# Graph network: two aggregation layers, dual MLP branches, merge and layer normalisation

A Trainium2 kernel in raw Bass, and a series of changes to it. Each change is traced through the code, then its result is given.

The kernel sweeps a 4096 by 4096 adjacency three times in eight panels of 512, each loaded by SP as eight slots of the SBUF buffer `ring`. In each sweep TensorE accumulates panel products in PSUM, while ScalarE, VectorE and, in the first two sweeps, GpSimd finish the previous panel: edge scaling, layer sums, LayerNorm, residuals. The first sweep also counts zero and large entries into `nz` and `sg`, from which, with the column sums, a flag decides whether a general version of that sweep runs. The last sweep stores its result from ScalarE's queue. Explicit semaphores order every hand-over between engines, and the class `Steps` counts dependent instructions on VectorE and GpSimd so that `settle` can wait for them.

## The inputs

The reference program's inputs, by name, type and shape:

~~~text
x: float32 [4096, 128]
adj: float32 [4096, 4096]
L0_gnn_W_in1: float32 [128, 256]
L0_gnn_b_in1: float32 [256]
L0_gnn_W_out1: float32 [256, 256]
L0_gnn_b_out1: float32 [256]
L0_gnn_W_self1: float32 [128, 256]
L0_gnn_b_self1: float32 [256]
L0_gnn_g1: float32 [256]
L0_gnn_be1: float32 [256]
L0_gnn_W_in2: float32 [256, 128]
L0_gnn_b_in2: float32 [128]
L0_gnn_W_out2: float32 [128, 128]
L0_gnn_b_out2: float32 [128]
L0_gnn_W_self2: float32 [256, 128]
L0_gnn_b_self2: float32 [128]
L0_gnn_g2: float32 [128]
L0_gnn_be2: float32 [128]
L1_gnn_x2: float32 [4096, 128]
L1_gnn_eps1: float32 [1]
L1_gnn_eps2: float32 [1]
L1_gnn_W1: float32 [3, 128, 128]
L1_gnn_b1: float32 [3, 128]
L1_gnn_W2: float32 [3, 128, 128]
L1_gnn_b2: float32 [3, 128]
L1_gnn_Wm: float32 [128, 256]
L1_gnn_bm: float32 [128]
~~~

## The kernel

This version passes the check below. Parts that the changes do not touch are left out, as marked.

~~~python
from contextlib import ExitStack
from types import SimpleNamespace
import concourse.bass as bass
from concourse import mybir
FP32 = mybir.dt.float32
F32R = mybir.dt.float32r
I32 = mybir.dt.int32
I8 = mybir.dt.int8
U8 = mybir.dt.uint8
ALU = mybir.AluOpType
ACT = mybir.ActivationFunctionType
AX = mybir.AxisListType
N = 4096
D = 128
H = 256
P = 128
PANEL = 512
PANELS = N // PANEL
SLOTS = 8
BLK = PANEL // P
CHUNKS = N // P
SLOTW = BLK * PANEL
THRESH = 1e-06
EPS = 1e-08
LN_EPS = 1e-05
BIG = 2.0 ** -7
CS_LIMIT = 0.99 * BIG / THRESH
RSQRT_SEED = float(0x5F3759DF)
ACT_ZERO_SLOTS = (0, 2, 4, 6, 7)
DVE_ZERO_SLOTS = tuple(q for q in range(SLOTS) if q not in ACT_ZERO_SLOTS)
class Steps:
    def __init__(self, eng, sem):
        self.eng, self.sem, self.base, self.n = eng, sem, 0, 0
    def did(self, ins):
        ins.then_inc(self.sem, 1)
        self.n += 1
    def settle(self):
        self.eng.wait_ge(self.sem, self.base + self.n)
    def enter(self, base):
        self.base, self.n = base, 0
def panel_loop(eng, steps, per_panel, body):
    body(0, 0)
    before = steps.n if steps else 0
    assert not steps or steps.base == 0
    with eng.Fori(0, (PANELS - 2) // 2) as pair:
        for k in range(2):
            p = pair * 2 + (1 + k)
            if steps:
                steps.enter(pair * (2 * per_panel) + (before + k * per_panel))
            body(p, (1 + k) % 2)
            assert not steps or steps.n == per_panel, (steps.n, per_panel)
    if steps:
        steps.enter(before + (PANELS - 2) * per_panel)
    body(PANELS - 1, (PANELS - 1) % 2)
def gnn_program(nc, x, adj, W_in1, b_in1, W_out1, b_out1, W_self1, b_self1, g1, be1,
# ... lines 56 to 58 left out
    with ctx:
        def sb(name, shape, dt=FP32, where=ctx):
            return where.enter_context(nc.sbuf_tensor(name, shape, dt))
        def sem(name):
            return ctx.enter_context(nc.semaphore(name))
        masked_dram = nc.dram_tensor("masked_adj", [N, N], FP32, kind="Internal").ap()
        cs_dram = nc.dram_tensor("column_sums", [N], FP32, kind="Internal").ap()
        ring = sb("ring", [P, SLOTS, SLOTW])
        vh = sb("vh", [P, CHUNKS, D], F32R)
        vl = sb("vl", [P, CHUNKS, D], F32R)
# ... lines 69 to 71 left out
        xts = sb("xts", [P, PANEL])
        xp = sb("xp", [P, 2, BLK, D])
        ident = sb("ident", [P, P])
        ones = sb("ones", [P, P])
        w1t = sb("w1t", [P, 3, D])
        w2t = sb("w2t", [P, 3, D])
        wmt = sb("wmt", [P, 2, D])
        g2B = sb("g2B", [P, D])
        be2B = sb("be2B", [P, D])
        bmB = sb("bmB", [P, D])
        bcol = sb("bcol", [P, 2, 3])
        scl = sb("scl", [P, 2])
        s_all = sb("s_all", [P, CHUNKS])
        cs_all = sb("cs_all", [P, CHUNKS])
        s4 = sb("s4", [P, BLK])
        bnst = sb("bnst", [P, BLK, 6])
        mv = sb("mv", [P, BLK, 2])
        ln = sb("ln", [P, 5, BLK])
        spare = sb("spare", [P, 1])
        flag_i = sb("flag_i", [P, 1], I32)
        only1 = ExitStack()
        xs = sb("xs", [P, CHUNKS, D], where=only1)
        acc = sb("acc", [P, SLOTW], where=only1)
        accf = sb("accf", [P, PANEL], where=only1)
        junk_a = sb("junk_a", [P, SLOTW], I8, where=only1)
        junk_b = sb("junk_b", [P, SLOTW], I8, where=only1)
        junk_d = sb("junk_d", [P, SLOTW], U8, where=only1)
        t1 = sb("t1", [P, BLK, H], where=only1)
        hT = sb("hT", [P, 2, PANEL], where=only1)
        diag = sb("diag", [P, BLK, P], where=only1)
        wA = sb("wA", [P, 2, H], where=only1)
        wB = sb("wB", [P, 2, H], where=only1)
        bw1B = sb("bw1B", [P, H], where=only1)
        bs1B = sb("bs1B", [P, H], where=only1)
        g1B = sb("g1B", [P, H], where=only1)
        be1B = sb("be1B", [P, H], where=only1)
        bb2B = sb("bb2B", [P, D], where=only1)
        bo2B = sb("bo2B", [P, D], where=only1)
        st = sb("st", [P, 2, 3, BLK], where=only1)
        ed = sb("ed", [P, 6, BLK], where=only1)
        nz = sb("nz", [P, PANELS * SLOTS], where=only1)
        sg = sb("sg", [P, PANELS * SLOTS], where=only1)
        fl = sb("fl", [P, 4], where=only1)
        nbig = sb("nbig", [P, 1], where=only1)
        crow = sb("crow", [CHUNKS, P], where=only1)
        bincol = sb("bincol", [P, 3], where=only1)
        only1.close()
        only23 = ExitStack()
        ctx.enter_context(only23)
# ... lines 121 to 124 left out
        ps = ctx.enter_context(nc.psum_tensor("ps", [P, 8, PANEL], FP32))
        stage = ring[:, SLOTS - 2:SLOTS, :].rearrange("p s n -> p (s n)")
        st_in1 = stage[:, 0:256]
        st_out1 = stage[:, 256:768].rearrange("p (c n) -> p c n", c=2)
# ... lines 129 to 138 left out
        SMALL, T = 2, (3, 4, 5, 6)
        def T2(i):
            return ps[:, T[i], :]
        weights_in = sem("weights_in")
        consts_in = sem("consts_in")
        x_in = sem("x_in")
        const_ready = sem("const_ready")
        setup_t = sem("setup_t")
        setup_c = sem("setup_c")
# ... lines 148 to 155 left out
        def pass1_sems(tag):
            names = ("slot_pe", "slot_act", "slot_dve", "folded", "sums_out", "edge_ready", "u_done", "xp_used",
                     "u_copied", "xt_copied", "p12_done", "t1_ready", "z_ready", "stats_ready", "normed",
                     "h_ready", "ht_done", "ht_copied", "w2_done", "v_done", "dve_step", "pool_step")
            return SimpleNamespace(**{n: sem(f"{n}_{tag}") for n in names})
        S1 = pass1_sems("a")
        S1.loaded, S1.xp_in = loaded, xp_in
        SG = pass1_sems("g")
# ... lines 164 to 209 left out
        def column_panel(src, p, q):
            return src.rearrange("(q b r) c -> r q b c", b=BLK, r=P)[:, q, :, bass.ds(p * PANEL, PANEL)]
        def row_panel(p, q):
            return adj[:, q * PANEL:(q + 1) * PANEL].rearrange("(k r) c -> r k c", r=P)[:, bass.ds(p * BLK, BLK), :]
        def blocks(t, p):
            return t[:, bass.ds(p * BLK, BLK)]
        def blocks3(t, p):
            return t[:, bass.ds(p * BLK, BLK), :]
        def one_block(t, p, b):
            return t[:, bass.ds(p * BLK + b, 1), :].rearrange("p o d -> p (o d)")
        def slot_view(q):
            return ring[:, q, :].rearrange("p (b c) -> p b c", b=BLK)
        def sp_pass1(sp, S, src, first_from):
            def panel(p, par):
                for q in range(SLOTS):
                    if first_from is not None and isinstance(p, int) and p == 0:
                        if q >= SLOTS - 2:
                            sp.wait_ge(setup_done, 1)
                    elif not (isinstance(p, int) and p == 0):
                        sp.wait_ge(S.slot_pe, p * SLOTS + (q + 1 - SLOTS))
                        sp.wait_ge(S.slot_act, p * SLOTS + (q + 1 - SLOTS))
                        sp.wait_ge(S.slot_dve, p * SLOTS + (q + 1 - SLOTS))
                    sp.dma_start(slot_view(q), column_panel(src, p, q)).then_inc(S.loaded[q], 16)
                    if q == 2:
                        if not (isinstance(p, int) and p == 0):
                            sp.wait_ge(S.xp_used, p - 1)
                        sp.dma_start(xp[:, par], blocks3(rows_of, p)).then_inc(S.xp_in[par], 16)
            panel_loop(sp, None, 0, panel)
        def sp_pass2(sp, src):
            def panel(p, par):
                for q in range(SLOTS):
                    if isinstance(p, int) and p == 0:
                        sp.wait_ge(S1.slot_pe, (PANELS - 1) * SLOTS + q + 1)
                        sp.wait_ge(S1.slot_act, (PANELS - 1) * SLOTS + q + 1)
                        sp.wait_ge(S1.slot_dve, (PANELS - 1) * SLOTS + q + 1)
                    else:
                        sp.wait_ge(hi2, p * (2 * SLOTS) + (2 * q + 2 - 2 * SLOTS))
                        sp.wait_ge(lo2, p * (2 * SLOTS) + (2 * q + 2 - 2 * SLOTS))
                    sp.dma_start(slot_view(q), column_panel(src, p, q)).then_inc(loaded[q], 16)
                if isinstance(p, int) and p < 2:
                    sp.wait_ge(S1.xp_used, PANELS - 1 + p)
                else:
                    sp.wait_ge(S1.xp_used, PANELS)
                    sp.wait_ge(res2, p - 1)
                sp.dma_start(xp[:, par], blocks3(rows_of, p)).then_inc(xp_in[par], 16)
            panel_loop(sp, None, 0, panel)
        def sp_x2(sp, p):
            sp.wait_ge(self_used, p + 1)
            sp.dma_start(self2[:, BLK * p:BLK * p + BLK, :], x2_rows[:, BLK * p:BLK * p + BLK, :]).then_inc(x2_in[p], 16)
        def sp_pass3(sp):
            def panel(p, par):
                for q in range(SLOTS):
                    if isinstance(p, int) and p == 0:
                        sp.wait_ge(hi2, (PANELS - 1) * 2 * SLOTS + 2 * q + 2)
                        sp.wait_ge(lo2, (PANELS - 1) * 2 * SLOTS + 2 * q + 2)
                    else:
                        sp.wait_ge(tr_done, p * CHUNKS + (BLK * (q + 1) - CHUNKS))
                    sp.dma_start(slot_view(q), row_panel(p, q)).then_inc(loaded[q], 16)
                if isinstance(p, int) and p == 0:
                    for k in range(PANELS):
                        sp_x2(sp, k)
            panel_loop(sp, None, 0, panel)
        def pe_pass1(pe, S):
            def stage_sums(r):
                pe.wait_ge(S.folded, r + 1)
                for b in range(BLK):
                    last = pe.matmul(ps[:, SMALL, b:b + 1], accf[:, b * P:(b + 1) * P], ones[:, 0:1],
                                     start=True, stop=True)
                last.then_inc(S.sums_out, 1)
# ... lines 279 to 299 left out
            def stage_hT(r):
                pe.wait_ge(S.h_ready, r + 1)
                for c in range(2):
                    for b in range(BLK):
                        last = pe.transpose(ps[:, T[c], b * P:(b + 1) * P], z[:, b, c * P:(c + 1) * P], ident[:, :])
                    last.then_inc(S.ht_done, 1)
            def stage_layer2(r):
                pe.wait_ge(S.ht_copied, r * 2 + 2)
                for b in range(BLK):
                    for c in range(2):
                        last = pe.matmul(ps[:, T[2 + b // 2], (b % 2) * H:(b % 2) * H + H],
                                         hT[:, c, b * P:(b + 1) * P], wB[:, c, :], start=(c == 0), stop=(c == 1))
                last.then_inc(S.w2_done, 1)
            def panel(p, par):
                after = {}
                if not (isinstance(p, int) and p == 0):
                    r, rp = p - 1, 1 - par
                    after = {0: lambda: stage_sums(r), 1: lambda: stage_own(r, rp), 2: lambda: stage_layer1(r),
                             4: lambda: stage_hT(r), 6: lambda: stage_layer2(r)}
                for q in range(SLOTS):
                    pe.wait_ge(S.loaded[q], (p + 1) * 16)
                    if q == 0 and not (isinstance(p, int) and p < 2):
                        pe.wait_ge(S.u_copied, p - 1)
                    for b in range(BLK):
                        k = BLK * q + b
                        last = pe.matmul(ps[:, par, :], xs[:, k, :], ring[:, q, b * PANEL:(b + 1) * PANEL],
                                         start=(k == 0), stop=False, skip_group_check=True)
                    last.then_inc(S.slot_pe, 1)
                    if q in after:
                        after[q]()
            panel_loop(pe, None, 0, panel)
            r = PANELS - 1
            stage_sums(r)
            stage_own(r, 1)
            stage_layer1(r)
            stage_hT(r)
            stage_layer2(r)
        def xp_count(r, par):
            if isinstance(r, int):
                return 16 * (r // 2 + 1)
            return (r - par) * 8 + 16
        def act_pass1(act, S, detect):
            def count_slot(p, q):
                act.wait_ge(S.loaded[q], (p + 1) * 16)
                col = p * SLOTS + q
                if detect:
                    if not (isinstance(p, int) and p == 0 and q == 0):
                        act.wait_ge(S.slot_act, p * SLOTS + q)
                    ins = act.activation(junk_a[:, :], ring[:, q, :], ACT.Sign, bias=nbig[:, :],
                                         accum_out=sg[:, bass.ds(col, 1)])
                    if q in ACT_ZERO_SLOTS:
                        ins = act.activation(junk_b[:, :], ring[:, q, :], ACT.Exp, scale=-2.0 ** 100,
                                             accum_out=nz[:, bass.ds(col, 1)])
                    ins.then_inc(S.slot_act, 1)
                else:
                    act.sem_inc(S.slot_act, 1)
            def copies(r, rp):
                act.wait_ge(S.u_done, r + 1)
                act.activation(uts[:, :], ps[:, rp, :], ACT.Copy).then_inc(S.u_copied, 1)
                act.wait_ge(S.xp_used, r + 1)
                act.activation(xts[:, :], T2(0), ACT.Copy).then_inc(S.xt_copied, 1)
            def normalise(r):
                act.wait_ge(S.stats_ready, r + 1)
                for b in range(BLK):
                    last = act.activation(z[:, b, :], z[:, b, :], ACT.Identity, scale=ln[:, 3, b:b + 1],
                                          bias=ln[:, 4, b:b + 1])
                last.then_inc(S.normed, 1)
            def relus(r):
                for c in range(2):
                    act.wait_ge(S.ht_done, r * 2 + (c + 1))
                    if c == 0 and not (isinstance(r, int) and r == 0):
                        act.wait_ge(S.w2_done, r)
                    act.activation(hT[:, c, :], T2(c), ACT.Relu).then_inc(S.ht_copied, 1)
            def panel(p, par):
                post = not (isinstance(p, int) and p == 0)
                for q in range(SLOTS):
                    count_slot(p, q)
                    if post and q == 1:
                        copies(p - 1, 1 - par)
                    if post and q == 3:
                        normalise(p - 1)
                    if post and q == 5:
                        relus(p - 1)
            panel_loop(act, None, 0, panel)
            r = PANELS - 1
            copies(r, 1)
            normalise(r)
            relus(r)
        def pool_pass1(pool, S):
            steps = Steps(pool, S.pool_step)
            def post(r, rp):
                pool.wait_ge(S.edge_ready, r + 1)
                if not (isinstance(r, int) and r == 0):
                    pool.wait_ge(S.z_ready, r)
                steps.did(pool.tensor_tensor(t1[:, :, :], bw1B[:, :].unsqueeze(1).to_broadcast([P, BLK, H]),
                                             st[:, rp, 2, :].unsqueeze(2).to_broadcast([P, BLK, H]), ALU.mult))
                steps.settle()
                pool.tensor_tensor(t1[:, :, :], t1[:, :, :], bs1B[:, :].unsqueeze(1).to_broadcast([P, BLK, H]),
                                   ALU.add).then_inc(S.t1_ready, 1)
                pool.wait_ge(S.normed, r + 1)
                steps.did(pool.tensor_tensor(z[:, :, :], z[:, :, :],
                                             g1B[:, :].unsqueeze(1).to_broadcast([P, BLK, H]), ALU.mult))
                steps.settle()
                pool.tensor_tensor(z[:, :, :], z[:, :, :], be1B[:, :].unsqueeze(1).to_broadcast([P, BLK, H]),
                                   ALU.add).then_inc(S.h_ready, 1)
            def panel(p, par):
                if not (isinstance(p, int) and p == 0):
                    post(p - 1, 1 - par)
            panel_loop(pool, steps, 2, panel)
            post(PANELS - 1, 1)
        def rsqrt_steps(steps, dve):
            v, half, y, t = ln[:, 0, :], ln[:, 1, :], ln[:, 3, :], ln[:, 2, :]
            steps.did(dve.tensor_scalar(v, mv[:, :, 1], LN_EPS, None, ALU.add))
            steps.settle()
            steps.did(dve.tensor_scalar(half.bitcast(I32), v.bitcast(I32), 1, None, ALU.arith_shift_right))
            steps.settle()
            steps.did(dve.tensor_scalar(y.bitcast(I32), half.bitcast(I32), -1.0, RSQRT_SEED, ALU.mult, ALU.add))
            steps.settle()
            for _ in range(4):
                steps.did(dve.tensor_tensor(t, y, y, ALU.mult))
                steps.settle()
                steps.did(dve.scalar_tensor_tensor(t, t, -0.5, v, ALU.mult, ALU.mult))
                steps.settle()
                steps.did(dve.scalar_tensor_tensor(y, t, 1.5, y, ALU.add, ALU.mult))
                steps.settle()
            return dve.scalar_tensor_tensor(ln[:, 4, :], mv[:, :, 0], -1.0, y, ALU.mult, ALU.mult)
        def ln_stats(steps, dve, rows):
            for b in range(BLK):
                steps.did(dve.bn_stats(bnst[:, b, :], rows(b)))
            steps.settle()
            dve.memset(spare[:, :], 0.0)
            for b in range(BLK):
                steps.did(dve.bn_aggr(mv[:, b, :], bnst[:, b, :]))
            steps.settle()
            return rsqrt_steps(steps, dve)
        def dve_pass1(dve, S, detect, per_panel):
            steps = Steps(dve, S.dve_step)
            def slot(p, q):
                dve.wait_ge(S.loaded[q], (p + 1) * 16)
                if detect and q in DVE_ZERO_SLOTS:
                    if not (isinstance(p, int) and p == 0 and q <= 1):
                        dve.wait_ge(S.slot_dve, p * SLOTS + (q if q > 1 else 0))
                    dve.tensor_scalar(junk_d[:, :], ring[:, q, :], 0.0, None, ALU.is_equal, ALU.add,
                                      accum_out=nz[:, bass.ds(p * SLOTS + q, 1)])
                if q == 1:
                    if not (isinstance(p, int) and p == 0):
                        dve.wait_ge(S.folded, p)
                    dve.tensor_tensor(acc[:, :], ring[:, 0, :], ring[:, 1, :], ALU.add).then_inc(S.slot_dve, 2)
                elif q > 1:
                    dve.wait_ge(S.slot_dve, p * SLOTS + q)
                    dve.tensor_tensor(acc[:, :], acc[:, :], ring[:, q, :], ALU.add).then_inc(S.slot_dve, 1)
            def fold(p):
                dve.wait_ge(S.slot_dve, p * SLOTS + SLOTS)
                steps.did(dve.tensor_tensor(acc[:, 0:2 * PANEL], acc[:, 0:2 * PANEL], acc[:, 2 * PANEL:], ALU.add))
                steps.settle()
                dve.tensor_tensor(accf[:, :], acc[:, 0:PANEL], acc[:, PANEL:2 * PANEL], ALU.add).then_inc(S.folded, 1)
            def edge(r, rp):
                cs, e, w = ps[:, SMALL, 0:BLK], ed, st[:, rp]
                dve.wait_ge(S.sums_out, r + 1)
                if detect:
                    steps.did(dve.tensor_copy(blocks(cs_all, r), cs))
                    steps.did(dve.tensor_scalar(e[:, 0, :], cs, EPS, None, ALU.add))
                else:
                    steps.did(dve.tensor_scalar(e[:, 1, :], cs, 0.0, None, ALU.add))
                    steps.did(dve.tensor_scalar(e[:, 0, :], blocks(cs_all, r), EPS, None, ALU.add))
                steps.did(dve.tensor_scalar(e[:, 2, :], cs, 0.0, None, ALU.not_equal))
                steps.settle()
                steps.did(dve.reciprocal(e[:, 1, :], e[:, 0, :]))
                steps.did(dve.tensor_scalar(w[:, 1, :], e[:, 2, :], -1.0, 1.0, ALU.mult, ALU.add))
                steps.settle()
                steps.did(dve.tensor_tensor(e[:, 3, :], cs, e[:, 1, :], ALU.mult))
                for b in range(BLK):
                    steps.did(dve.tensor_scalar(diag[:, b, :], ident[:, :], w[:, 1, b:b + 1], None, ALU.mult))
                steps.settle()
                steps.did(dve.tensor_scalar(e[:, 0, :], e[:, 3, :], EPS, None, ALU.add))
                steps.settle()
                steps.did(dve.reciprocal(e[:, 4, :], e[:, 0, :]))
                steps.settle()
                steps.did(dve.tensor_tensor(e[:, 5, :], e[:, 4, :], e[:, 2, :], ALU.mult))
                steps.settle()
                steps.did(dve.tensor_tensor(e[:, 1, :], e[:, 1, :], e[:, 5, :], ALU.mult))
                steps.did(dve.tensor_tensor(e[:, 3, :], e[:, 3, :], e[:, 5, :], ALU.mult))
                steps.settle()
                steps.did(dve.tensor_tensor(w[:, 0, :], e[:, 1, :], w[:, 1, :], ALU.add))
                steps.did(dve.tensor_tensor(w[:, 2, :], e[:, 3, :], w[:, 1, :], ALU.add))
                steps.settle()
                dve.tensor_copy(blocks(s_all, r), w[:, 0, :]).then_inc(S.edge_ready, 1)
            def layer1(r, rp):
                dve.wait_ge(S.t1_ready, r + 1)
                if not (isinstance(r, int) and r == 0):
                    dve.wait_ge(S.v_done, r)
                    dve.wait_ge(S.ht_done, r * 2)
                for b in range(BLK):
                    dve.wait_ge(S.p12_done, r * BLK + (b + 1))
                    steps.did(dve.scalar_tensor_tensor(z[:, b, :], ps[:, T[b], 0:H], st[:, rp, 0, b:b + 1],
                                                       t1[:, b, :], ALU.mult, ALU.add))
                steps.settle()
                for b in range(BLK):
                    ins = dve.tensor_tensor(z[:, b, :], z[:, b, :], ps[:, T[b], H:2 * H], ALU.add)
                    steps.did(ins)
                steps.settle()
                dve.sem_inc(S.z_ready, 1)
                ln_stats(steps, dve, lambda b: z[:, b, :]).then_inc(S.stats_ready, 1)
            def layer2(r, rp):
                dve.wait_ge(S.w2_done, r + 1)
                v, t = z[:, :, 0:D], z[:, :, D:2 * D]
# ... lines 506 to 521 left out
                dve.sem_inc(S.v_done, 1)
            def panel(p, par):
                post = not (isinstance(p, int) and p == 0)
                if post:
                    r, rp = p - 1, 1 - par
                for q in range(SLOTS):
                    slot(p, q)
                    if post and q == 1:
                        edge(r, rp)
                    if post and q == 3:
                        layer1(r, rp)
                if post:
                    dve.wait_ge(S.sums_out, p)
                fold(p)
                if post:
                    layer2(r, rp)
# ... lines 538 to 543 left out
        def general_gate(eng, gate):
            eng.drain().then_inc(gate, 1)
            eng.wait_ge(gate, 5)
# ... lines 547 to 591 left out
        def pe_general(pe):
            general_gate(pe, gen_enter)
            pe.transpose(ps[0:CHUNKS, T[0], 0:P], cs_all[:, :], ident[:, :]).then_inc(gen_cs_t, 1)
            pe_pass1(pe, SG)
            general_gate(pe, gen_leave)
        def act_general(act):
            general_gate(act, gen_enter)
            act.wait_ge(gen_cs_t, 1)
            act.activation(crow[:, :], ps[0:CHUNKS, T[0], 0:P], ACT.Copy).then_inc(gen_cs_row, 1)
            act_pass1(act, SG, False)
            general_gate(act, gen_leave)
        def pool_general(pool):
            general_gate(pool, gen_enter)
            pool_pass1(pool, SG)
            general_gate(pool, gen_leave)
        def general(eng, path):
            eng.wait_ge(flag_ready, 1)
            flag = eng.value_load(flag_i[0:1, 0:1], min_val=0, max_val=1)
            with eng.If(flag > 0):
                path(eng)
        PER_DVE1, PER_DVE1G, PER_DVE2, PER_DVE3 = 59, 59, 54, 26
        HALF = SLOTW // 2
        def half_of(t, h):
            k = h % 4
            return t[:, 2 * k:2 * k + 2, :].rearrange("p a n -> p (a n)")
        def split_waits(eng, p, h):
            if isinstance(p, int) and p == 0:
                if h >= 4:
                    eng.wait_ge(used2, h - 3)
            else:
                eng.wait_ge(used2, p * (2 * SLOTS) + (h - 3))
        def act_pass2(act):
            act.wait_ge(S1.v_done, PANELS)
            def half(p, h):
                if h % 2 == 0:
                    act.wait_ge(loaded[h // 2], (p + (PANELS + 1)) * 16)
                split_waits(act, p, h)
                act.activation(half_of(mh, h), ring[:, h // 2, (h % 2) * HALF:(h % 2 + 1) * HALF],
                               ACT.Copy).then_inc(hi2, 1)
            def post_a(r, rp):
                act.wait_ge(used2, r * (2 * SLOTS) + 2 * SLOTS)
                act.activation(uts[:, :], ps[:, rp, :], ACT.Copy).then_inc(y_copied, 1)
            def norm(r, which, dst):
                act.wait_ge(stats2, r * 2 + (which + 1))
                for b in range(BLK):
                    last = act.activation(dst(b), z[:, b, 0:D], ACT.Identity, scale=ln[:, 3, b:b + 1],
                                          bias=ln[:, 4, b:b + 1])
                last.then_inc(normed2, 1)
            def panel(p, par):
                post = not (isinstance(p, int) and p == 0)
                for h in range(2 * SLOTS):
                    half(p, h)
                    if post and h == 1:
                        post_a(p - 1, 1 - par)
                    if post and h == 7:
                        norm(p - 1, 0, lambda b: z[:, b, D:2 * D])
                    if post and h == 13:
                        norm(p - 1, 1, lambda b: z[:, b, D:2 * D])
# ... lines 650 to 653 left out
            norm(r, 1, lambda b: z[:, b, D:2 * D])
        def pool_pass2(pool):
            steps = Steps(pool, pool_step2)
            def post(r):
                pool.wait_ge(normed2, r * 2 + 1)
                steps.did(pool.tensor_tensor(z[:, :, D:2 * D], z[:, :, D:2 * D],
                                             g2B[:, :].unsqueeze(1).to_broadcast([P, BLK, D]), ALU.mult))
                steps.settle()
                pool.tensor_tensor(z[:, :, D:2 * D], z[:, :, D:2 * D],
                                   be2B[:, :].unsqueeze(1).to_broadcast([P, BLK, D]), ALU.add).then_inc(affine2, 1)
            def panel(p, par):
                if not (isinstance(p, int) and p == 0):
                    post(p - 1)
            panel_loop(pool, steps, 1, panel)
            post(PANELS - 1)
        def dve_pass2(dve):
# ... lines 670 to 677 left out
            def layer(r):
# ... lines 679 to 687 left out
                ln_stats(steps, dve, lambda b: z[:, b, 0:D]).then_inc(stats2, 1)
            def residual(r, rp):
                dve.wait_ge(affine2, r + 1)
                dve.wait_ge(xp_in[rp], xp2_count(r, rp))
                steps.did(dve.scalar_tensor_tensor(z[:, :, 0:D], z[:, :, D:2 * D], 0.0, xp[:, rp], ALU.max, ALU.add))
                steps.settle()
                dve.sem_inc(res2, 1)
                ln_stats(steps, dve, lambda b: z[:, b, 0:D]).then_inc(stats2, 1)
            def split_x1(r):
# ... lines 697 to 702 left out
                dve.sem_inc(x1_done, 1)
            def panel(p, par):
                post = not (isinstance(p, int) and p == 0)
                for h in range(2 * SLOTS):
                    half(p, h)
                    if post and h == 5:
                        layer(p - 1)
                    if post and h == 11:
                        residual(p - 1, 1 - par)
                if post:
                    split_x1(p - 1)
# ... lines 714 to 718 left out
        def xp2_count(r, par):
            if isinstance(r, int):
                return 16 * (PANELS // 2 + r // 2 + 1)
            return (r - par) * 8 + (16 + 8 * PANELS)
        def pe_pass2(pe):
            def stage(r):
# ... lines 725 to 729 left out
                last.then_inc(yt_done, 1)
            def panel(p, par):
                post = not (isinstance(p, int) and p == 0)
                for h in range(2 * SLOTS):
                    pe.wait_ge(hi2, p * (2 * SLOTS) + (h + 1))
                    if h == 0:
                        if isinstance(p, int) and p < 2:
                            pe.wait_ge(S1.u_copied, PANELS)
                        else:
                            pe.wait_ge(y_copied, p - 1)
                    for a in range(2):
                        k = 2 * h + a
                        m = mh[:, 2 * (h % 4) + a, :]
                        pe.matmul(ps[:, par, :], vh[:, k, :], m, start=(k == 0), stop=False)
                        pe.matmul(ps[:, par, :], vl[:, k, :], m, start=False, stop=False)
                    pe.wait_ge(lo2, p * (2 * SLOTS) + (h + 1))
                    for a in range(2):
                        k = 2 * h + a
                        last = pe.matmul(ps[:, par, :], vh[:, k, :], ml[:, 2 * (h % 4) + a, :], start=False,
                                         stop=(k == CHUNKS - 1))
                    last.then_inc(used2, 1)
                    if post and h == 3:
                        stage(p - 1)
# ... lines 753 to 756 left out
        def pe_pass3(pe):
# ... lines 758 to 785 left out
            def mlp(r, layer):
                if layer == 0:
                    pe.wait_ge(a_copied, r * 2 + 2)
                    if not (isinstance(r, int) and r == 0):
                        pe.wait_ge(z3_ready, r)
                else:
                    pe.wait_ge(relu_done, r * 6 + 2 * layer)
                for g, (w, src) in enumerate(((w1t, uts), (w2t, xts))):
                    last = pe.matmul(ps[:, M3[g], :], w[:, layer, :], src[:, :], start=True, stop=True)
                    last.then_inc(mlp_done, 1)
            def merge(r):
                pe.wait_ge(relu_done, r * 6 + 6)
                for b in range(BLK):
                    pe.matmul(ps[:, M3[0], b * P:(b + 1) * P], uts[:, b * P:(b + 1) * P], wmt[:, 0, :],
                              start=True, stop=False, skip_group_check=True)
                    last = pe.matmul(ps[:, M3[0], b * P:(b + 1) * P], xts[:, b * P:(b + 1) * P], wmt[:, 1, :],
                                     start=False, stop=True, skip_group_check=True)
                last.then_inc(merged, 1)
            pe.wait_ge(x1_done, PANELS)
            pe.wait_ge(x2_hi, PANELS)
            pe.wait_ge(x2_lo, PANELS)
            def panel(p, par):
                post = not (isinstance(p, int) and p == 0)
                if not (isinstance(p, int) and p < 2):
                    pe.wait_ge(a_copied, p * 2 - 2)
                if isinstance(p, int) and p == 0:
                    transposes(p, 0)
                for k in range(CHUNKS):
                    if k + 1 < CHUNKS:
                        transposes(p, k + 1)
                    elif not (isinstance(p, int) and p == PANELS - 1):
                        transposes(p + 1, 0)
                    products(p, par, k)
                    if post and k in (3, 7, 11):
                        mlp(p - 1, (k - 3) // 4)
                    if post and k == 15:
                        merge(p - 1)
            panel_loop(pe, None, 0, panel)
            r = PANELS - 1
            for layer in range(3):
                mlp(r, layer)
            merge(r)
        def act_x2(act):
            for k in range(PANELS):
                act.wait_ge(used2, (PANELS - 1) * 2 * SLOTS + 2 * k + 2)
                act.wait_ge(x2_in[k], 16)
                act.activation(vh[:, BLK * k:BLK * k + BLK, :], self2[:, BLK * k:BLK * k + BLK, :],
                               ACT.Copy).then_inc(x2_hi, 1)
        def dve_x2(dve):
            for k in range(PANELS):
                dve.wait_ge(x2_in[k], 16)
                dve.wait_ge(x2_hi, k + 1)
                dve.tensor_tensor(vl[:, BLK * k:BLK * k + BLK, :], self2[:, BLK * k:BLK * k + BLK, :],
                                  vh[:, BLK * k:BLK * k + BLK, :].bitcast(FP32), ALU.subtract).then_inc(x2_lo, 1)
        def buffer_free(eng, p, k):
            if isinstance(p, int) and p == 0:
                if k >= 8:
                    eng.wait_ge(used3, k - 7)
                else:
                    eng.wait_ge(used2, PANELS * 2 * SLOTS)
            else:
                eng.wait_ge(used3, p * CHUNKS + (k - 7))
        def act_pass3(act):
            act_x2(act)
            def chunk(p, k):
                act.wait_ge(tr_done, p * CHUNKS + (k + 1))
                buffer_free(act, p, k)
                act.activation(mh[:, k % 8, :], ps[:, TR[k % 2], :], ACT.Copy).then_inc(hi3, 1)
            def copies(r, rp):
                act.wait_ge(used3, r * CHUNKS + CHUNKS)
                if not (isinstance(r, int) and r == 0):
                    act.wait_ge(merged, r)
                for g, dst in enumerate((uts, xts)):
                    act.activation(dst[:, :], ps[:, A3[rp][g], :], ACT.Copy, scale=scl[:, g:g + 1]) \
                        .then_inc(a_copied, 1)
            def relus(r, layer):
                for g, dst in enumerate((uts, xts)):
                    act.wait_ge(mlp_done, r * 6 + (2 * layer + 2))
                    act.activation(dst[:, :], ps[:, M3[g], :], ACT.Relu, bias=bcol[:, g, layer:layer + 1]) \
                        .then_inc(relu_done, 1)
            def norm(r, rp):
                act.wait_ge(stats3, r + 1)
                for b in range(BLK):
                    last = act.activation(z[:, b, D:2 * D], z[:, b, 0:D], ACT.Identity, scale=ln[:, 3, b:b + 1],
                                          bias=ln[:, 4, b:b + 1])
                last.then_inc(normed3, 1)
                act.wait_ge(normed3, r + 1)
                act.dma_start(blocks3(out_rows, r), z[:, :, D:2 * D]).then_inc(stored, 16)
            def panel(p, par):
                post = not (isinstance(p, int) and p == 0)
                for k in range(CHUNKS):
                    chunk(p, k)
                    if post and k == 0:
                        copies(p - 1, 1 - par)
                    if post and k in (4, 8, 12):
                        relus(p - 1, (k - 4) // 4)
                    if post and k == 24:
                        norm(p - 1, 1 - par)
            panel_loop(act, None, 0, panel)
            r = PANELS - 1
            copies(r, 1)
            for layer in range(3):
                relus(r, layer)
            norm(r, 1)
            act.wait_ge(stored, 16 * PANELS)
        def dve_pass3(dve):
            dve_x2(dve)
            steps = Steps(dve, dve_step3)
            def chunk(p, k):
                buffer_free(dve, p, k)
                dve.wait_ge(hi3, p * CHUNKS + (k + 1))
                dve.tensor_tensor(ml[:, k % 8, :], ps[:, TR[k % 2], :], mh[:, k % 8, :].bitcast(FP32),
                                  ALU.subtract).then_inc(lo3, 1)
            def residual(r, rp):
                if not (isinstance(r, int) and r == 0):
                    dve.wait_ge(normed3, r)
                zz = z[:, :, 0:D]
                steps.did(dve.tensor_tensor(zz, blocks3(x1h, r).bitcast(FP32), blocks3(x1l, r).bitcast(FP32), ALU.add))
                steps.settle()
                steps.did(dve.tensor_tensor(zz, zz, bmB[:, :].unsqueeze(1).to_broadcast([P, BLK, D]), ALU.add))
                steps.settle()
                dve.wait_ge(merged, r + 1)
                steps.did(dve.tensor_tensor(zz, zz, ps[:, M3[0], :].rearrange("p (b d) -> p b d", b=BLK), ALU.add))
                steps.settle()
                dve.sem_inc(z3_ready, 1)
                if not (isinstance(r, int) and r == 0):
                    dve.wait_ge(stored, r * 16)
                ln_stats(steps, dve, lambda b: z[:, b, 0:D]).then_inc(stats3, 1)
            def panel(p, par):
                post = not (isinstance(p, int) and p == 0)
                for k in range(CHUNKS):
                    chunk(p, k)
                    if post and k == 18:
                        residual(p - 1, 1 - par)
            panel_loop(dve, steps, PER_DVE3, panel)
            residual(PANELS - 1, 1)
        block = ctx.enter_context(nc.Block())
        @block.sync
        def _(sp):
            sp.dma_start(st_in1, W_in1).then_inc(weights_in, 16)
            sp.dma_start(st_out1, W_out1.rearrange("(c k) n -> k c n", c=2)).then_inc(weights_in, 16)
            sp.dma_start(st_in2, W_in2.rearrange("(c k) n -> k c n", c=2)).then_inc(weights_in, 16)
            sp.dma_start(st_out2, W_out2).then_inc(weights_in, 16)
            sp.dma_start(st_w1, W1.rearrange("l o i -> o l i")).then_inc(weights_in, 16)
            sp.dma_start(st_w2, W2.rearrange("l o i -> o l i")).then_inc(weights_in, 16)
# ... lines 931 to 941 left out
        @block.gpsimd
        def _(pool):
            pool.memset(ident[:, :], 0.0).then_inc(const_ready, 1)
            pool.memset(ones[:, :], 1.0).then_inc(const_ready, 1)
            pool.memset(nbig[:, :], -BIG).then_inc(const_ready, 1)
            pool.wait_ge(const_ready, 3)
            pool.affine_select(out=ident[:, :], in_=ident[:, :], compare_op=ALU.not_equal, fill=1.0, base=0,
                               pattern=[[-1, P]], channel_multiplier=1).then_inc(const_ready, 1)
            pool_pass1(pool, S1)
            general(pool, pool_general)
            pool_pass2(pool)
        @block.scalar
        def _(act):
# ... lines 955 to 984 left out
        def _(pe):
            pe.wait_ge(const_ready, 4)
            pe.wait_ge(weights_in, 16 * 7)
            for c in range(2):
# ... lines 989 to 1011 left out
        def _(dve):
            dve.wait_ge(const_ready, 4)
            dve.wait_ge(consts_in, 16 * 17)
            for k in range(3):
# ... lines 1016 to 1027 left out
            steps = dve_pass1(dve, S1, True, PER_DVE1)
            dve.wait_ge(S1.slot_act, PANELS * SLOTS)
            dve.scalar_tensor_tensor(sg[:, :], nz[:, :], 2.0, sg[:, :], ALU.mult, ALU.add, accum_out=fl[:, 0:1])
            dve.reduce_max(fl[:, 1:2], cs_all[:, :], AX.X)
# ... lines 1032 to 1036 left out
            dve.wait_ge(bad_summed, 1)
            dve.tensor_scalar(flag_i[:, :], ps[:, SMALL, 8:9], 1.0, None, ALU.min).then_inc(flag_ready, 1)
            general(dve, dve_general)
            dve_pass2(dve)
            dve_pass3(dve)
_INS = ['x', 'adj'] + ['L0_gnn_' + n for n in ('W_in1', 'b_in1', 'W_out1', 'b_out1', 'W_self1', 'b_self1', 'g1', 'be1',
                                               'W_in2', 'b_in2', 'W_out2', 'b_out2', 'W_self2', 'b_self2', 'g2', 'be2')] \
    + ['L1_gnn_' + n for n in ('x2', 'eps1', 'eps2', 'W1', 'b1', 'W2', 'b2', 'Wm', 'bm')]
_OUTS = [((N, D), 'float32')]
def kernel(**inputs):
# ... lines 1047 to 1052 left out
    for name in _INS:
        a = _np.ascontiguousarray(inputs[name])
        arrays[f"in_{name}_dram"] = a
        args.append(nc.dram_tensor(f"in_{name}_dram", a.shape, _mybir.dt.from_np(a.dtype), kind="ExternalInput").ap())
    for i, (shape, dtype) in enumerate(_OUTS):
        dt = _mybir.dt.from_np(_np.dtype(dtype))
        args.append(nc.dram_tensor(f"out_{i}_dram", shape, dt, kind="ExternalOutput").ap())
# ... lines 1060 to 1064 left out
~~~

## The check

Each version is built for the chip and then run in the instruction-level simulator with its race detector on. The run must end, and the outputs must be finite and agree with the reference within bounds. A version can fail by a data race (a PSUM bank conflict among them), a semaphore race, a deadlock, NaN or inf, wrong values, a read of memory that it has not written, or a refusal by the build. The simulator fills memory that was never written with NaN and refuses most reads of bytes that still belong to an earlier tile.

## Change 1, to the kernel above

~~~diff
--- before.py
+++ after.py
@@ -87,14 +87,12 @@
         bnst = sb("bnst", [P, BLK, 6])
         mv = sb("mv", [P, BLK, 2])
         ln = sb("ln", [P, 5, BLK])
-        spare = sb("spare", [P, 1])
         flag_i = sb("flag_i", [P, 1], I32)
         only1 = ExitStack()
         xs = sb("xs", [P, CHUNKS, D], where=only1)
         acc = sb("acc", [P, SLOTW], where=only1)
         accf = sb("accf", [P, PANEL], where=only1)
         junk_a = sb("junk_a", [P, SLOTW], I8, where=only1)
-        junk_b = sb("junk_b", [P, SLOTW], I8, where=only1)
         junk_d = sb("junk_d", [P, SLOTW], U8, where=only1)
         t1 = sb("t1", [P, BLK, H], where=only1)
         hT = sb("hT", [P, 2, PANEL], where=only1)
@@ -342,13 +340,12 @@
             def count_slot(p, q):
                 act.wait_ge(S.loaded[q], (p + 1) * 16)
                 col = p * SLOTS + q
+                ops = []
                 if detect:
-                    if not (isinstance(p, int) and p == 0 and q == 0):
-                        act.wait_ge(S.slot_act, p * SLOTS + q)
                     ins = act.activation(junk_a[:, :], ring[:, q, :], ACT.Sign, bias=nbig[:, :],
                                          accum_out=sg[:, bass.ds(col, 1)])
                     if q in ACT_ZERO_SLOTS:
-                        ins = act.activation(junk_b[:, :], ring[:, q, :], ACT.Exp, scale=-2.0 ** 100,
+                        ins = act.activation(junk_a[:, :], ring[:, q, :], ACT.Exp, scale=-2.0 ** 100,
                                              accum_out=nz[:, bass.ds(col, 1)])
                     ins.then_inc(S.slot_act, 1)
                 else:
@@ -391,8 +388,9 @@
                 pool.wait_ge(S.edge_ready, r + 1)
                 if not (isinstance(r, int) and r == 0):
                     pool.wait_ge(S.z_ready, r)
-                steps.did(pool.tensor_tensor(t1[:, :, :], bw1B[:, :].unsqueeze(1).to_broadcast([P, BLK, H]),
-                                             st[:, rp, 2, :].unsqueeze(2).to_broadcast([P, BLK, H]), ALU.mult))
+                pool.wait_ge(const_ready, 4)
+                for b in range(BLK):
+                    steps.did(pool.tensor_scalar(t1[:, b, :], bw1B[:, :], st[:, rp, 2, b:b + 1], None, ALU.mult))
                 steps.settle()
                 pool.tensor_tensor(t1[:, :, :], t1[:, :, :], bs1B[:, :].unsqueeze(1).to_broadcast([P, BLK, H]),
                                    ALU.add).then_inc(S.t1_ready, 1)
@@ -405,7 +403,7 @@
             def panel(p, par):
                 if not (isinstance(p, int) and p == 0):
                     post(p - 1, 1 - par)
-            panel_loop(pool, steps, 2, panel)
+            panel_loop(pool, steps, 5, panel)
             post(PANELS - 1, 1)
         def rsqrt_steps(steps, dve):
             v, half, y, t = ln[:, 0, :], ln[:, 1, :], ln[:, 3, :], ln[:, 2, :]
@@ -427,7 +425,7 @@
             for b in range(BLK):
                 steps.did(dve.bn_stats(bnst[:, b, :], rows(b)))
             steps.settle()
-            dve.memset(spare[:, :], 0.0)
+            dve.wait_ge(const_ready, 4)
             for b in range(BLK):
                 steps.did(dve.bn_aggr(mv[:, b, :], bnst[:, b, :]))
             steps.settle()
@@ -437,8 +435,6 @@
             def slot(p, q):
                 dve.wait_ge(S.loaded[q], (p + 1) * 16)
                 if detect and q in DVE_ZERO_SLOTS:
-                    if not (isinstance(p, int) and p == 0 and q <= 1):
-                        dve.wait_ge(S.slot_dve, p * SLOTS + (q if q > 1 else 0))
                     dve.tensor_scalar(junk_d[:, :], ring[:, q, :], 0.0, None, ALU.is_equal, ALU.add,
                                       accum_out=nz[:, bass.ds(p * SLOTS + q, 1)])
                 if q == 1:
~~~

The change drops `spare` and `junk_b`, sends both ACT passes to `junk_a`, removes waits before the `junk_a` and `junk_d` writes, replaces a memset with a wait, and splits the pool multiply per block. Two things are to be checked: whether successive ACT writes to `junk_a` are ordered without the `slot_act` wait, and whether `pool_pass1` makes exactly five counted steps per panel.

In panel 0, slot 0, `count_slot` waits for `S.loaded[q]` to reach 16 and issues the Sign pass into `junk_a[:, :]`. Slot 0 is in `ACT_ZERO_SLOTS`, so the Exp pass comes next, and its output is now `junk_a[:, :]` as well. No wait stands between them, and only the Exp carries `ins.then_inc(S.slot_act, 1)`. The Trainium skill's page "ScalarE: Activation LUTs" states that back-to-back ACTIVATEs overlap by about 93 ns. Two unordered writes therefore meet on the 2048 bytes per partition of `junk_a`, a data race.

`pool_pass1` counts four `pool.tensor_scalar` blocks and one `z` multiply, 4 + 1 = 5, as `panel_loop(pool, steps, 5, panel)` expects. That place holds.

Slot 1's Sign also follows slot 0's Exp with only a `loaded` wait, a second unordered pair, but it comes later in the queue. The sums go to `sg` and `nz`, and the printed code treats `junk_a` as discarded output, so a chip would not be harmed. The race detector still refuses the version.

Verdict: it fails with a data race.

Result: the version failed with a data race.

~~~text
RaceCondition: Single-core race (core 0)
WRITE(junk_a) without proper synchronization with prior op WRITE(junk_a) which is Activation instruction #23, but this WRITE is only synchronized with Activation instructions through #0.
Prior Instruction I-1568 : ACT Activation wait:S[loaded0]>=16 out=[dt.int8@junk_a_set:[[2048, 128], [1, 2048]], dt.float32@sg_set:[[64, 128], [1, 1]]] in=[dt.float32@ring_set:[[16384, 128], [1, 2048]], dt.float32@nbig_set:[[1, 128], [1, 1]], 1, 0] func=ActivationFunctionType.Sign 
Current Instruction I-1569 : ACT Activation out=[dt.int8@junk_a_set:[[2048, 128], [1, 2048]], dt.float32@nz_set:[[64, 128], [1, 1]]] in=[dt.float32@ring_set:[[16384, 128], [1, 2048]], 0, -1267650600228229400000000000000, 0] func=ActivationFunctionType.Exp  update:S[slot_act_a]++1
~~~

## Change 2, to the kernel above

~~~diff
--- before.py
+++ after.py
@@ -846,6 +846,7 @@
             else:
                 eng.wait_ge(used3, p * CHUNKS + (k - 7))
         def act_pass3(act):
+            act.sem_inc(stored, 16)
             act_x2(act)
             def chunk(p, k):
                 act.wait_ge(tr_done, p * CHUNKS + (k + 1))
@@ -853,8 +854,6 @@
                 act.activation(mh[:, k % 8, :], ps[:, TR[k % 2], :], ACT.Copy).then_inc(hi3, 1)
             def copies(r, rp):
                 act.wait_ge(used3, r * CHUNKS + CHUNKS)
-                if not (isinstance(r, int) and r == 0):
-                    act.wait_ge(merged, r)
                 for g, dst in enumerate((uts, xts)):
                     act.activation(dst[:, :], ps[:, A3[rp][g], :], ACT.Copy, scale=scl[:, g:g + 1]) \
                         .then_inc(a_copied, 1)
@@ -865,6 +864,7 @@
                         .then_inc(relu_done, 1)
             def norm(r, rp):
                 act.wait_ge(stats3, r + 1)
+                act.wait_ge(stored, r * 16 + 16)
                 for b in range(BLK):
                     last = act.activation(z[:, b, D:2 * D], z[:, b, 0:D], ACT.Identity, scale=ln[:, 3, b:b + 1],
                                           bias=ln[:, 4, b:b + 1])
~~~

The change adds 16 to `stored` at the start of `act_pass3`, removes the `merged` wait from `copies`, and adds a `stored` wait to `norm`. Two things are to be checked: whether `merge` has finished reading `uts` and `xts` before `copies` overwrites them, and whether the closing wait for `16 * PANELS` on `stored` covers the last output store.

`merge(r - 1)` reads `uts` and `xts` and raises `merged` to r on its last matmul; matmuls complete in program order. `residual(r - 1)` on VectorE waits for `merged` at r and only afterwards raises `stats3` to r. ACT runs `norm(r - 1)` at chunk 24 of panel r, where it waits for `stats3` at r, and reaches `copies(r)` after that panel. The overwrite therefore stays behind `merge` even without the removed wait.

`act.sem_inc(stored, 16)` puts `stored` at 16 before any store. Eight calls of `norm` each start one `act.dma_start` that adds 16, so the total is 16 + 8 × 16 = 144. The new wait in `norm(7)` asks for 7 × 16 + 16 = 128, which the first seven stores complete. The eighth store is then issued, and the closing `act.wait_ge(stored, 16 * PANELS)` asks for the same 128.

That wait passes at once, and the wait in `residual` reaches only 112. The end of the program is not ordered after the step from 128 to 144, a semaphore race, and the last 512 output rows may still be in flight.

Verdict: it fails with a semaphore race.

Result: the version failed with a semaphore race.

~~~text
SemaphoreRace: The program ends on core 0 but no engine of the core is ordered after these semaphore increments. Wait for each on core 0 before the program ends (a plain Pool drain also waits for Pool's own DMAs):
  semaphore $221 stored: Activation (I-3045) (incremented it to 144)
~~~

## Change 3, to the kernel above

~~~diff
--- before.py
+++ after.py
@@ -427,7 +427,7 @@
             for b in range(BLK):
                 steps.did(dve.bn_stats(bnst[:, b, :], rows(b)))
             steps.settle()
-            dve.memset(spare[:, :], 0.0)
+            dve.wait_ge(const_ready, 4)
             for b in range(BLK):
                 steps.did(dve.bn_aggr(mv[:, b, :], bnst[:, b, :]))
             steps.settle()
@@ -437,8 +437,6 @@
             def slot(p, q):
                 dve.wait_ge(S.loaded[q], (p + 1) * 16)
                 if detect and q in DVE_ZERO_SLOTS:
-                    if not (isinstance(p, int) and p == 0 and q <= 1):
-                        dve.wait_ge(S.slot_dve, p * SLOTS + (q if q > 1 else 0))
                     dve.tensor_scalar(junk_d[:, :], ring[:, q, :], 0.0, None, ALU.is_equal, ALU.add,
                                       accum_out=nz[:, bass.ds(p * SLOTS + q, 1)])
                 if q == 1:
~~~

The change replaces the `spare` memset in `ln_stats` with a wait on `const_ready`, and removes the `slot_dve` wait before the zero count that writes `junk_d`. Two things are to be checked: whether successive writes of `junk_d` are ordered by the `slot_dve` waits that remain, and whether every `bn_aggr` reads `bnst` only after its `bn_stats` has completed.

`DVE_ZERO_SLOTS` is (1, 3, 5). Each zero count writes `junk_d` and is followed on VectorE by that slot's add, which raises `slot_dve` to p × 8 + 2 at slot 1 and by 1 at each later slot. Slot 2 waits for p × 8 + 2, slot 1's add, before slot 3 counts. Slot 4 waits for p × 8 + 4, slot 3's add, before slot 5 counts. `fold(p)` waits for p × 8 + 8 before the next panel begins. A `slot_dve` wait for an add issued after the earlier count lies between any two `junk_d` writes, and VectorE's queue is strict FIFO, so an add's increment stands behind the count before it. The writes are ordered.

`ln_stats` passes four `bn_stats` to `steps.did`, and `steps.settle()` waits for `self.base + self.n`, which includes all four, before the first `bn_aggr`. The memset was never counted, so totals such as 59 stand. `const_ready` receives 3 + 1 = 4 increments, and VectorE already waits for 4 at its start, so the new wait cannot block.

Verdict: it passes the check.

Result: the version passed the check.

## Change 4, on top of change 3

~~~diff
--- before.py
+++ after.py
@@ -94,7 +94,6 @@
         acc = sb("acc", [P, SLOTW], where=only1)
         accf = sb("accf", [P, PANEL], where=only1)
         junk_a = sb("junk_a", [P, SLOTW], I8, where=only1)
-        junk_b = sb("junk_b", [P, SLOTW], I8, where=only1)
         junk_d = sb("junk_d", [P, SLOTW], U8, where=only1)
         t1 = sb("t1", [P, BLK, H], where=only1)
         hT = sb("hT", [P, 2, PANEL], where=only1)
@@ -342,13 +341,12 @@
             def count_slot(p, q):
                 act.wait_ge(S.loaded[q], (p + 1) * 16)
                 col = p * SLOTS + q
+                ops = []
                 if detect:
-                    if not (isinstance(p, int) and p == 0 and q == 0):
-                        act.wait_ge(S.slot_act, p * SLOTS + q)
                     ins = act.activation(junk_a[:, :], ring[:, q, :], ACT.Sign, bias=nbig[:, :],
                                          accum_out=sg[:, bass.ds(col, 1)])
                     if q in ACT_ZERO_SLOTS:
-                        ins = act.activation(junk_b[:, :], ring[:, q, :], ACT.Exp, scale=-2.0 ** 100,
+                        ins = act.activation(junk_a[:, :], ring[:, q, :], ACT.Exp, scale=-2.0 ** 100,
                                              accum_out=nz[:, bass.ds(col, 1)])
                     ins.then_inc(S.slot_act, 1)
                 else:
@@ -427,7 +425,7 @@
             for b in range(BLK):
                 steps.did(dve.bn_stats(bnst[:, b, :], rows(b)))
             steps.settle()
-            dve.wait_ge(const_ready, 4)
+            dve.memset(spare[:, :], 0.0)
             for b in range(BLK):
                 steps.did(dve.bn_aggr(mv[:, b, :], bnst[:, b, :]))
             steps.settle()
~~~

The change removes `junk_b`, sends the Sign and Exp passes both to `junk_a`, drops the `slot_act` wait in `count_slot`, adds an unused list, and restores the `spare` memset. Two things are to be checked: whether successive ACT writes to `junk_a` are ordered, and whether each `slot_act` increment still means that every ACT read of `ring[:, q, :]` has finished.

Both passes of `count_slot` now name `junk_a[:, :]` as output. At p = 0 and q = 0 the ACT queue holds the `loaded` wait for 16, the Sign, and then the Exp, because 0 is in `ACT_ZERO_SLOTS`. Nothing is waited for between the two, and the single `ins.then_inc(S.slot_act, 1)` sits on the Exp. The Trainium skill's page "ScalarE: Activation LUTs" gives an overlap of about 93 ns for back-to-back ACTIVATEs, so the Exp can begin before the Sign has ended. The very first slot holds a data race on `junk_a`.

The dropped wait opens a second one: slot 1's Sign follows slot 0's Exp behind only a `loaded` wait, which in panel 0 says nothing about ACT. It comes one slot later.

`ins` is the Exp where there is one and otherwise the Sign, and ScalarE's queue is strict FIFO, so `slot_act` still stands behind both reads of `ring[:, q, :]`. Only the discarded output collides; the sums in `sg` and `nz` would be unharmed on a chip, but the race detector refuses the program.

Verdict: it fails with a data race.

Result: the version failed with a data race.

~~~text
RaceCondition: Single-core race (core 0)
WRITE(junk_a) without proper synchronization with prior op WRITE(junk_a) which is Activation instruction #23, but this WRITE is only synchronized with Activation instructions through #0.
Prior Instruction I-1536 : ACT Activation wait:S[loaded0]>=16 out=[dt.int8@junk_a_set:[[2048, 128], [1, 2048]], dt.float32@sg_set:[[64, 128], [1, 1]]] in=[dt.float32@ring_set:[[16384, 128], [1, 2048]], dt.float32@nbig_set:[[1, 128], [1, 1]], 1, 0] func=ActivationFunctionType.Sign 
Current Instruction I-1537 : ACT Activation out=[dt.int8@junk_a_set:[[2048, 128], [1, 2048]], dt.float32@nz_set:[[64, 128], [1, 1]]] in=[dt.float32@ring_set:[[16384, 128], [1, 2048]], 0, -1267650600228229400000000000000, 0] func=ActivationFunctionType.Exp  update:S[slot_act_a]++1
~~~
